# Static fill schedule: a new work budget per slot pair, a shorter softplus gap, and the next row's input transposes moved ahead of the down projection

A Trainium2 kernel in raw Bass, reviewed for correctness before it was run.

## The reference

~~~python
import numpy as np
import jax
import jax.numpy as jnp
def _softmax(x, axis=-1):
    return jax.nn.softmax(x, axis=axis)
def _gelu(x):
    return jax.nn.gelu(x, approximate=True)
def _silu(x):
    return jax.nn.silu(x)
def _sigmoid(x):
    return jax.nn.sigmoid(x)
def _layernorm(x, axis=-1, eps=1e-05):
    m = jnp.mean(x, axis=axis, keepdims=True)
    v = jnp.var(x, axis=axis, keepdims=True)
    return (x - m) / jnp.sqrt(v + eps)
def _scatter_add(tgt, idx, src, axis=0):
    return tgt.at[idx].add(src)
def _segment_sum(src, seg, n):
    return jax.ops.segment_sum(src, seg, n)
kernel_name = 'mk_sandwich_d1_jaxref_r4_19d24e'
def setup_inputs(seed: int=0):
    np.random.seed(seed)
    _w = jnp.asarray
    def _L0_attn_setup():
        import jax, jax.numpy as jnp
        import numpy as np
        D_MODEL = 256
        D_STATE = 16
        EXPAND = 2
        D_CONV = 4
        D_INNER = D_MODEL * EXPAND
        DT_RANK = 64
        BATCH = 2
        SEQLEN = 512
        def _causal_conv_silu(x, w, b):
            K = w.shape[-1]
            xc = jnp.transpose(x, (0, 2, 1))
            xc = jnp.pad(xc, ((0, 0), (0, 0), (K - 1, 0)))
            y = jax.lax.conv_general_dilated(xc, w, (1,), 'VALID', dimension_numbers=('NCH', 'OIH', 'NCH'), feature_group_count=w.shape[0])
            y = y + b[None, :, None]
            return jax.nn.silu(jnp.transpose(y, (0, 2, 1)))
        def _ssm_scan(x, dt, A, Bm, Cm, D, z):
            def step(h, inp):
                x_t, dt_t, B_t, C_t = inp
                dA = jnp.exp(dt_t[:, :, None] * A[None])
                h = dA * h + (dt_t * x_t)[:, :, None] * B_t[:, None, :]
                y = jnp.einsum('bdn,bn->bd', h, C_t) + D * x_t
                return (h, y)
            Bz, L, Di = x.shape
            h0 = jnp.zeros((Bz, Di, A.shape[1]), x.dtype)
            xs = (x.swapaxes(0, 1), dt.swapaxes(0, 1), Bm.swapaxes(0, 1), Cm.swapaxes(0, 1))
            _, ys = jax.lax.scan(step, h0, xs)
            return ys.swapaxes(0, 1) * jax.nn.silu(z)
        def _branch(x_in, z, conv_w, conv_b, xp_w, dt_w, dt_b, A_log, Dp):
            xc = _causal_conv_silu(x_in, conv_w, conv_b)
            proj = xc @ xp_w.T
            dt, Bm, Cm = jnp.split(proj, [DT_RANK, DT_RANK + D_STATE], axis=-1)
            dt = jax.nn.softplus(dt @ dt_w.T + dt_b)
            return _ssm_scan(xc, dt, -jnp.exp(A_log), Bm, Cm, Dp, z)
        key = jax.random.key(seed)
        ks = jax.random.split(key, 16)
        s = 0.02
        inp = {'u': jax.random.normal(ks[0], (BATCH, SEQLEN, D_MODEL), jnp.float32), 'in_proj_w': jax.random.normal(ks[1], (2 * D_INNER, D_MODEL), jnp.float32) * s, 'out_proj_w': jax.random.normal(ks[2], (D_MODEL, D_INNER), jnp.float32) * s, 'fwd_conv_w': jax.random.normal(ks[3], (D_INNER, 1, D_CONV), jnp.float32) * 0.1, 'fwd_conv_b': jax.random.normal(ks[4], (D_INNER,), jnp.float32) * 0.01, 'fwd_x_proj_w': jax.random.normal(ks[5], (DT_RANK + 2 * D_STATE, D_INNER), jnp.float32) * s, 'fwd_dt_w': jax.random.normal(ks[6], (D_INNER, DT_RANK), jnp.float32) * s, 'fwd_dt_b': jax.random.normal(ks[7], (D_INNER,), jnp.float32) * 0.01, 'fwd_A_log': jnp.tile(jnp.log(jnp.arange(1, D_STATE + 1, dtype=jnp.float32)), (D_INNER, 1)), 'fwd_D': jnp.ones((D_INNER,), jnp.float32), 'bwd_conv_w': jax.random.normal(ks[8], (D_INNER, 1, D_CONV), jnp.float32) * 0.1, 'bwd_conv_b': jax.random.normal(ks[9], (D_INNER,), jnp.float32) * 0.01, 'bwd_x_proj_w': jax.random.normal(ks[10], (DT_RANK + 2 * D_STATE, D_INNER), jnp.float32) * s, 'bwd_dt_w': jax.random.normal(ks[11], (D_INNER, DT_RANK), jnp.float32) * s, 'bwd_dt_b': jax.random.normal(ks[12], (D_INNER,), jnp.float32) * 0.01, 'bwd_A_log': jnp.tile(jnp.log(jnp.arange(1, D_STATE + 1, dtype=jnp.float32)), (D_INNER, 1)), 'bwd_D': jnp.ones((D_INNER,), jnp.float32)}
        return inp
    _L0_attn_in = _L0_attn_setup()
    def _L0_ffn_setup():
        import jax, jax.numpy as jnp
        import numpy as np
        DIM = 256
        HIDDEN = 768
        SCALE = 1.0 / 127.0
        def _dequant(w_int, dtype):
            return w_int.astype(dtype) * jnp.asarray(SCALE, dtype)
        key = jax.random.key(seed)
        k_x, k_g, k_u, k_d = jax.random.split(key, 4)
        x = jax.random.normal(k_x, (4, 512, DIM), dtype=jnp.float32)
        w_gate = jax.random.randint(k_g, (HIDDEN, DIM), -127, 128, dtype=jnp.int32)
        w_up = jax.random.randint(k_u, (HIDDEN, DIM), -127, 128, dtype=jnp.int32)
        w_down = jax.random.randint(k_d, (DIM, HIDDEN), -127, 128, dtype=jnp.int32)
        return {'x': x, 'w_gate': w_gate, 'w_up': w_up, 'w_down': w_down}
    _L0_ffn_in = _L0_ffn_setup()
    _d = {'L0_attn_u': _L0_attn_in['u'], 'L0_attn_in_proj_w': _L0_attn_in['in_proj_w'], 'L0_attn_out_proj_w': _L0_attn_in['out_proj_w'], 'L0_attn_fwd_conv_w': _L0_attn_in['fwd_conv_w'], 'L0_attn_fwd_conv_b': _L0_attn_in['fwd_conv_b'], 'L0_attn_fwd_x_proj_w': _L0_attn_in['fwd_x_proj_w'], 'L0_attn_fwd_dt_w': _L0_attn_in['fwd_dt_w'], 'L0_attn_fwd_dt_b': _L0_attn_in['fwd_dt_b'], 'L0_attn_fwd_A_log': _L0_attn_in['fwd_A_log'], 'L0_attn_fwd_D': _L0_attn_in['fwd_D'], 'L0_attn_bwd_conv_w': _L0_attn_in['bwd_conv_w'], 'L0_attn_bwd_conv_b': _L0_attn_in['bwd_conv_b'], 'L0_attn_bwd_x_proj_w': _L0_attn_in['bwd_x_proj_w'], 'L0_attn_bwd_dt_w': _L0_attn_in['bwd_dt_w'], 'L0_attn_bwd_dt_b': _L0_attn_in['bwd_dt_b'], 'L0_attn_bwd_A_log': _L0_attn_in['bwd_A_log'], 'L0_attn_bwd_D': _L0_attn_in['bwd_D'], 'L0_ffn_w_gate': _L0_ffn_in['w_gate'], 'L0_ffn_w_up': _L0_ffn_in['w_up'], 'L0_ffn_w_down': _L0_ffn_in['w_down']}
    _x0 = _d['L0_attn_u']
    _d['L0_attn_u'] = jax.random.normal(jax.random.fold_in(jax.random.key(seed), 1), (8, 512, 256), dtype=_x0.dtype)
    del _x0
    return _d
def reference(L0_attn_u, L0_attn_in_proj_w, L0_attn_out_proj_w, L0_attn_fwd_conv_w, L0_attn_fwd_conv_b, L0_attn_fwd_x_proj_w, L0_attn_fwd_dt_w, L0_attn_fwd_dt_b, L0_attn_fwd_A_log, L0_attn_fwd_D, L0_attn_bwd_conv_w, L0_attn_bwd_conv_b, L0_attn_bwd_x_proj_w, L0_attn_bwd_dt_w, L0_attn_bwd_dt_b, L0_attn_bwd_A_log, L0_attn_bwd_D, L0_ffn_w_gate, L0_ffn_w_up, L0_ffn_w_down):
    def _L0_attn_ref(u, in_proj_w, out_proj_w, fwd_conv_w, fwd_conv_b, fwd_x_proj_w, fwd_dt_w, fwd_dt_b, fwd_A_log, fwd_D, bwd_conv_w, bwd_conv_b, bwd_x_proj_w, bwd_dt_w, bwd_dt_b, bwd_A_log, bwd_D):
        import jax, jax.numpy as jnp
        import numpy as np
        D_MODEL = 256
        D_STATE = 16
        EXPAND = 2
        D_CONV = 4
        D_INNER = D_MODEL * EXPAND
        DT_RANK = 64
        BATCH = 2
        SEQLEN = 512
        def _causal_conv_silu(x, w, b):
            K = w.shape[-1]
            xc = jnp.transpose(x, (0, 2, 1))
            xc = jnp.pad(xc, ((0, 0), (0, 0), (K - 1, 0)))
            y = jax.lax.conv_general_dilated(xc, w, (1,), 'VALID', dimension_numbers=('NCH', 'OIH', 'NCH'), feature_group_count=w.shape[0])
            y = y + b[None, :, None]
            return jax.nn.silu(jnp.transpose(y, (0, 2, 1)))
        def _ssm_scan(x, dt, A, Bm, Cm, D, z):
            def step(h, inp):
                x_t, dt_t, B_t, C_t = inp
                dA = jnp.exp(dt_t[:, :, None] * A[None])
                h = dA * h + (dt_t * x_t)[:, :, None] * B_t[:, None, :]
                y = jnp.einsum('bdn,bn->bd', h, C_t) + D * x_t
                return (h, y)
            Bz, L, Di = x.shape
            h0 = jnp.zeros((Bz, Di, A.shape[1]), x.dtype)
            xs = (x.swapaxes(0, 1), dt.swapaxes(0, 1), Bm.swapaxes(0, 1), Cm.swapaxes(0, 1))
            _, ys = jax.lax.scan(step, h0, xs)
            return ys.swapaxes(0, 1) * jax.nn.silu(z)
        def _branch(x_in, z, conv_w, conv_b, xp_w, dt_w, dt_b, A_log, Dp):
            xc = _causal_conv_silu(x_in, conv_w, conv_b)
            proj = xc @ xp_w.T
            dt, Bm, Cm = jnp.split(proj, [DT_RANK, DT_RANK + D_STATE], axis=-1)
            dt = jax.nn.softplus(dt @ dt_w.T + dt_b)
            return _ssm_scan(xc, dt, -jnp.exp(A_log), Bm, Cm, Dp, z)
        xz = u @ in_proj_w.T
        x_in, z = jnp.split(xz, 2, axis=-1)
        y_fwd = _branch(x_in, z, fwd_conv_w, fwd_conv_b, fwd_x_proj_w, fwd_dt_w, fwd_dt_b, fwd_A_log, fwd_D)
        x_flip, z_flip = (x_in[:, ::-1, :], z[:, ::-1, :])
        y_bwd = _branch(x_flip, z_flip, bwd_conv_w, bwd_conv_b, bwd_x_proj_w, bwd_dt_w, bwd_dt_b, bwd_A_log, bwd_D)[:, ::-1, :]
        return (y_fwd + y_bwd) @ out_proj_w.T
    def _L0_ffn_ref(x, w_gate, w_up, w_down):
        import jax, jax.numpy as jnp
        import numpy as np
        DIM = 256
        HIDDEN = 768
        SCALE = 1.0 / 127.0
        def _dequant(w_int, dtype):
            return w_int.astype(dtype) * jnp.asarray(SCALE, dtype)
        wg = _dequant(w_gate, x.dtype)
        wu = _dequant(w_up, x.dtype)
        wd = _dequant(w_down, x.dtype)
        gate = jnp.einsum('bsd,hd->bsh', x, wg)
        up = jnp.einsum('bsd,hd->bsh', x, wu)
        h = jax.nn.silu(gate) * up
        return jnp.einsum('bsh,dh->bsd', h, wd)
    x = L0_attn_u
    x = x + _layernorm(_L0_attn_ref(_layernorm(x, axis=-1), L0_attn_in_proj_w, L0_attn_out_proj_w, L0_attn_fwd_conv_w, L0_attn_fwd_conv_b, L0_attn_fwd_x_proj_w, L0_attn_fwd_dt_w, L0_attn_fwd_dt_b, L0_attn_fwd_A_log, L0_attn_fwd_D, L0_attn_bwd_conv_w, L0_attn_bwd_conv_b, L0_attn_bwd_x_proj_w, L0_attn_bwd_dt_w, L0_attn_bwd_dt_b, L0_attn_bwd_A_log, L0_attn_bwd_D), axis=-1)
    x = x + _layernorm(_L0_ffn_ref(_layernorm(x, axis=-1), L0_ffn_w_gate, L0_ffn_w_up, L0_ffn_w_down), axis=-1)
    return x
_drawn_inputs = setup_inputs
def setup_inputs(seed=0):
    import zlib
    import numpy as np
    out = dict(_drawn_inputs(seed))
    spreads = {'L0_attn_fwd_D': (1.0, 0.2), 'L0_attn_bwd_D': (1.0, 0.2)}
    factors = {'L0_attn_fwd_x_proj_w': 27.996,
     'L0_attn_fwd_dt_w': 64.0,
     'L0_attn_fwd_dt_b': 64.0,
     'L0_attn_fwd_A_log': 64.0,
     'L0_attn_bwd_x_proj_w': 27.859,
     'L0_attn_bwd_dt_w': 64.0,
     'L0_attn_bwd_dt_b': 64.0,
     'L0_attn_bwd_A_log': 64.0}
    for name, (base, spread) in spreads.items():
        noise = np.random.default_rng([zlib.crc32(name.encode()), seed]).standard_normal(out[name].shape)
        drawn = base * np.exp(spread * noise) if base else spread * noise
        out[name] = jnp.asarray(drawn.astype(out[name].dtype))
    for name, factor in factors.items():
        out[name] = (out[name] * factor).astype(out[name].dtype)
    return out
~~~

## The kernel before

This version passed the check below.

Parts that the change does not touch are left out, as marked.

~~~python
from contextlib import ExitStack
import concourse.bass as bass
from concourse import mybir
F32 = mybir.dt.float32
I32 = mybir.dt.int32
ALU = mybir.AluOpType
ACT = mybir.ActivationFunctionType
P = 128
BATCH, L, D_MODEL = 8, 512, 256
D_INNER, N_STATE, DT_RANK, D_CONV = 512, 16, 64, 4
HIDDEN = 768
J = D_INNER // P
K_MODEL = D_MODEL // P
T = L // P
H = HIDDEN // P
PROJ = DT_RANK + 2 * N_STATE
BIAS_ROW = PROJ
PAD = D_CONV - 1
STEPS = 2 * N_STATE
SLOTS = STEPS * J
RING = 4
BEHIND = 0
GATE_SLOT = J + BEHIND - 1
SLOT_WORK = 1.2
DT_GAP = 6
NORM_GAP = {"norm_x1": (2, 3), "norm_in": (2, 3)}
LN_EPS = 1e-5
SCALE = 1.0 / 127.0
A_LOG_MAX = 84.0
TAIL, HERE, NEXT = -1, 0, 1
WORK = {"dt_bwd": (1, 1), "dt_fwd": (1, 1), "gated_t": (.5, 1), "out_proj": (4, 4), "z": (2, 2), "x1_t": (.5, 1),
        "gate_proj": (2, 2), "up_proj": (2, 2), "down_proj": (6, 6), "x_t": (.5, 1), "in_proj": (2, 2),
        "conv_fwd": (4, 4), "conv_bwd": (4, 4), "x_proj": (4, 4), "c_t": (.5, 1), "d_term": (2, 2)}
def several(name, whose, args, first=0):
    return [(name, k, whose, first) for k in args]
START = (
    [("norm_in", 0, HERE, 0)] + several("x_t", HERE, range(K_MODEL))
    + [(name, j, HERE, 0) for j in range(J) for name in ("in_proj", "conv_fwd")]
    + [("x_proj", 0, HERE, 0)] + several("dt_fwd", HERE, [0]) + [("c_t", 0, HERE, 0)] + several("dt_fwd", HERE, range(1, J)))
FIRST_ONLY = (
    several("conv_bwd", HERE, range(J), 2) + [("x_proj", 1, HERE, 0), ("c_t", 1, HERE, 0)]
    + [x for k in (0, 2) for x in several("dt_bwd", HERE, [k]) + several("d_term", HERE, [k]) + several("z", HERE, [k, k + 1])
       + several("dt_bwd", HERE, [k + 1]) + several("d_term", HERE, [k + 1])] + [("norm_in", 0, NEXT, 0)])
OTHERS_ONLY = (
    several("d_term", HERE, range(2, T)) + [("gate", 0, TAIL, GATE_SLOT)] + several("gated_t", TAIL, range(J), GATE_SLOT + 2)
    + [("out_proj", 0, TAIL, 0), ("x_proj", 1, HERE, 0), ("out_proj", 1, TAIL, 0), ("norm_x1", 0, TAIL, 0)]
    + several("z", HERE, range(T)) + [("c_t", 1, HERE, 0), ("dt_bwd", 0, HERE, 0)] + several("x1_t", TAIL, range(K_MODEL))
    + several("gate_proj", TAIL, range(0, 2)) + several("up_proj", TAIL, range(0, 2)) + [("dt_bwd", 1, HERE, 0)]
    + several("gate_proj", TAIL, range(2, 4)) + several("up_proj", TAIL, range(2, 4)) + [("dt_bwd", 2, HERE, 0)]
    + several("gate_proj", TAIL, range(4, 6)) + several("up_proj", TAIL, range(4, 6)) + [("norm_in", 0, NEXT, 0)]
    + [("dt_bwd", 3, HERE, 0)] + several("down_proj", TAIL, range(2)))
AFTER = (
    several("x_t", NEXT, range(K_MODEL)) + several("in_proj", NEXT, range(J)) + several("conv_fwd", NEXT, range(J))
    + [("x_proj", 0, NEXT, 0)] + [(name, j, NEXT, 0) for j in range(J) for name in ("dt_fwd", "conv_bwd")]
    + [("c_t", 0, NEXT, 0)] + several("d_term", NEXT, range(0, 2)))
LAGS = {
    "sp": {"": (4, {"gate": 0, "z": 0, "down_proj": 6})},
    "act": {"": (4, {})},
    "dve": {"stats": (0, {}), "": (2, {"gate": 0, "up_proj": 0})},
    "pool": {"sum": (6, {}), "dt": (8, {}), "": (10, {})},
}
PAIRED = {("z", k, HERE): ("z", k + 1, HERE) for k in range(0, T, 2)}
PAIRED |= {("conv_fwd", j, NEXT): ("conv_fwd", j + 1, NEXT) for j in range(0, J, 2)}
PAIRED |= {("conv_bwd", j, HERE): ("conv_bwd", j + 1, HERE) for j in range(0, J, 2)}
PAIRED |= {("gate_proj", i, TAIL): ("gate_proj", i + 1, TAIL) for i in range(0, H, 2)}
ON_VECTOR = ("out_proj", "down_proj", "up_proj")
LAYERNORMS = ("in", "attn", "x1", "ffn")
STATS = ("norm_in", "norm_x1", "out_proj", "down_proj")
def needs(name, arg):
    return {
        "in_proj": [("x_t", k) for k in range(K_MODEL)],
        "conv_fwd": [("in_proj", arg)], "conv_bwd": [("in_proj", arg)],
        "x_proj": [("conv_bwd" if arg else "conv_fwd", j) for j in range(J)],
        "c_t": [("x_proj", arg)], "dt_fwd": [("x_proj", 0)], "dt_bwd": [("x_proj", 1)],
        "d_term": [("conv_bwd", j) for j in range(J)],
        "out_proj": [("gated_t", k) for k in range(J)],
        "gate_proj": [("x1_t", k) for k in range(K_MODEL)],
        "down_proj": [("up_proj", i) for i in range(H)],
    }.get(name, [])
def place(order, on_vector):
    out, fills, done, last_dt, ready = [], [], 0.0, -DT_GAP, 0
    last = {}
    for name, arg, whose, first in order:
        if name not in WORK:
            slot = max(first, out[-1][0] + NORM_GAP[name][0] if name in NORM_GAP else 0)
            ready = slot + NORM_GAP.get(name, (0, 0))[1]
            last[name, arg, whose] = slot
            out.append((slot, name, arg, whose, 0))
            continue
        work, chunks = WORK[name]
        if name in ("x1_t", "x_t"):
            first = max(first, ready)
        if name in ("dt_fwd", "dt_bwd"):
            first = max(first, last_dt + DT_GAP)
        for use in fills[-2:-1] + [x for x in last if x[:2] in needs(name, arg) and x[2] == whose]:
            lag, by_name = LAGS["dve"][""] if use[0] in on_vector else (0, {})
            first = max(first, last[PAIRED.get(use, use)] + by_name.get(use[0], lag) + 1)
        for chunk in range(chunks):
            done = max(done, first * SLOT_WORK)
            slot = int(done / SLOT_WORK + 1e-6) // 2 * 2 + 1
            out.append((slot, name, arg, whose, chunk))
            done += work / chunks
        last[name, arg, whose] = slot
        fills.append((name, arg, whose))
        if name in ("dt_fwd", "dt_bwd"):
            last_dt = slot
    assert out[-1][0] < SLOTS, out[-1]
    lists = {"pe": sorted(out, key=lambda x: x[0])}
    for engine, lags in LAGS.items():
        mine = []
        for name, arg, whose in last:
            slot = last[PAIRED.get((name, arg, whose), (name, arg, whose)) if engine == "act" else (name, arg, whose)]
            for part, (lag, by_name) in lags.items():
                if part and name not in (STATS if part == "stats" else ("dt_fwd", "dt_bwd")):
                    continue
                mine.append((min((slot + by_name.get(name, lag)) // 2 * 2 + 1, SLOTS - 1), name, arg, whose, part))
        lists[engine] = sorted(mine, key=lambda x: x[0])
    return lists
def in_order(order):
    lists = {"pe": [(0, name, arg, whose, chunk) for name, arg, whose, _ in order for chunk in range(WORK.get(name, (0, 1))[1])]}
    for engine, lags in LAGS.items():
        lists[engine] = [(0, name, arg, whose, part) for name, arg, whose, _ in order for part in lags if not part or name in (STATS if part == "stats" else ("dt_fwd", "dt_bwd"))]
    return lists
STARTING = in_order(START)
FIRST = place(FIRST_ONLY + AFTER, (*ON_VECTOR, "d_term"))
OTHER = place(OTHERS_ONLY + AFTER, ON_VECTOR)
ENDING = in_order([x for x in OTHERS_ONLY if x[2] == TAIL])
def fill_numbers():
    order = [(0, x) for x in STARTING["pe"]]
    for it in range(BATCH):
        order += [(it + x[3], x) for x in (OTHER if it else FIRST)["pe"] if it + x[3] < BATCH]
    order += [(BATCH - 1, x) for x in ENDING["pe"]]
    fills = [(row, *x[1:3]) for row, x in order if x[1] in WORK and x[4] == 0]
    assert len(set(fills)) == len(fills)
    return {x: n for n, x in enumerate(fills)}
FILL_NUMBERS = fill_numbers()
PER_ITERATION = len([x for x in OTHER["pe"] if x[1] in WORK and x[4] == 0])
assert PER_ITERATION % 2 == 0
class Row:
    def __init__(self, number, i=None, step=0):
        self.number, self.i, self.step = number, i, step
        self.parity = number % 2
    def __add__(self, n):
        return Row(self.number + n, self.i, self.step)
    def count(self, per, more):
        fixed = per * self.number + more
        if self.i is None:
            return fixed if fixed > 0 else None
        return self.i * (per * self.step) + fixed
    def first(self):
        return self.i is None and self.number == 0
    def last(self):
        return self.i is None and self.number == BATCH - 1
    def index(self):
        return self.number if self.i is None else self.i * self.step + self.number
class Fill:
    def __init__(self, row, name, arg):
        self.row = row
        self.number = FILL_NUMBERS[row.number, name, arg]
        self.bank = self.number % 2
    def later(self, per_iteration):
        return 0 if self.row.i is None else self.row.i * (per_iteration * self.row.step)
    def filled(self):
        return self.later(PER_ITERATION) + (self.number + 1)
    def emptied(self, after=1):
        half = self.number // 2 + after
        return self.later(PER_ITERATION // 2) + half if half > 0 else None
def wait(eng, semaphore, value):
    if value is not None:
        eng.wait_ge(semaphore, value)
def walk(eng, engine, unit, piece, drain):
    def iteration(row, lists, following):
        for slot in range(SLOTS):
            unit(row, slot)
            for _, name, arg, whose, part in (x for x in lists[engine] if x[0] == slot):
                if whose != NEXT or following:
                    piece(row + whose, name, arg, part)
    def pieces(row, lists):
        for _, name, arg, _, part in lists[engine]:
            piece(row, name, arg, part)
    pieces(Row(0), STARTING)
    iteration(Row(0), FIRST, True)
    with eng.Fori(0, (BATCH - 2) // 2) as i:
        iteration(Row(1, i, 2), OTHER, True)
        iteration(Row(2, i, 2), OTHER, True)
    iteration(Row(BATCH - 1), OTHER, False)
    drain(Row(BATCH - 1))
    pieces(Row(BATCH - 1), ENDING)
def build(nc, a, out):
    ctx = ExitStack()
    with ctx:
        def sb(name, shape, dt=F32):
            return ctx.enter_context(nc.sbuf_tensor(name, shape, dt))
        def sem(name):
            return ctx.enter_context(nc.semaphore(name))
        decay = ctx.enter_context(nc.psum_tensor("decay", [P, RING, L], F32))
        h_t = ctx.enter_context(nc.psum_tensor("h_t", [P, 2, D_INNER], F32))
        banks = ctx.enter_context(nc.psum_tensor("banks", [P, 2, 512], F32))
        w_in = sb("w_in", [P, K_MODEL, 2 * D_INNER])
        w_conv = sb("w_conv", [P, 2, J, D_CONV])
        b_conv = sb("b_conv", [P, 2, J])
        conv_diag = sb("conv_diag", [P, 2, J, D_CONV, P])
        w_skip = sb("w_skip", [P, 2, J])
        skip_diag = sb("skip_diag", [P, 2, J, P])
        w_xproj = sb("w_xproj", [P, 2, J, PROJ])
        w_dt = sb("w_dt", [PROJ + 1, 2, D_INNER])
        a_neg = sb("a_neg", [P, 2, J, N_STATE])
        w_out = sb("w_out", [P, J, D_MODEL])
        w_gate = sb("w_gate", [P, K_MODEL, HIDDEN])
        w_up = sb("w_up", [P, K_MODEL, HIDDEN])
        w_down = sb("w_down", [P, H, D_MODEL])
        ident = sb("ident", [P, P])
        eps = sb("eps", [P, 1])
        marker = sb("marker", [P, 1])
        x = sb("x", [P, T, D_MODEL])
        x1 = sb("x1", [P, T, D_MODEL])
        normed_t = sb("normed_t", [P, K_MODEL, L])
        stats = sb("stats", [P, T, 6])
        mean_vars = {k: sb(f"mean_var_{k}", [P, T, 2]) for k in LAYERNORMS}
        log_vars = {k: sb(f"log_var_{k}", [P, T]) for k in LAYERNORMS}
        rstds = {k: sb(f"rstd_{k}", [P, T]) for k in LAYERNORMS}
        shifts = sb("shifts", [P, T])
        x_in = sb("x_in", [P, J, L + 2 * PAD])
        xc = sb("xc", [P, 2, J, L])
        proj = sb("proj", [PROJ + 1, 2, L])
        c_nat = sb("c_nat", [P, 2, 2, T, N_STATE])
        sp_e = sb("sp_e", [P, L])
        sp_log = sb("sp_log", [P, L])
        sp_w = sb("sp_w", [P, L])
        sp_relu = sb("sp_relu", [P, L])
        dt = sb("dt", [P, 2, J, L])
        dtx = sb("dtx", [P, 2, J, L])
        b_wide = sb("b_wide", [P, RING, L])
        drive = sb("drive", [P, RING, L])
        h = sb("h", [P, 2, J, L])
        acc = sb("acc", [P, 2, T, D_INNER])
        z = sb("z", [P, T, D_INNER])
        hidden = sb("hidden", [P, H, L])
        gated_t = hidden[:, 0:J, :]
        normed = hidden[:, J:H, :].rearrange("p i (t d) -> p (i t) d", d=D_MODEL)
        gate_i32 = acc[:, :, :, :].rearrange("p a t d -> p (a t d)")[:, 0:K_MODEL * HIDDEN].bitcast(I32)
        up_i32 = acc[:, :, :, :].rearrange("p a t d -> p (a t d)")[:, K_MODEL * HIDDEN:2 * K_MODEL * HIDDEN].bitcast(I32)
        down_i32 = hidden[:, :, :].rearrange("p a b -> p (a b)")[:, 0:H * D_MODEL].bitcast(I32)
        b_rows = nc.dram_tensor("b_rows", (2, 2, N_STATE, L), F32, kind="Internal").ap()
        w_in_loaded, w_conv_loaded, w_rest_loaded, w_int_loaded = map(sem, ("w_in_loaded", "w_conv_loaded", "w_rest_loaded", "w_int_loaded"))
        ident_zeroed, ident_made, consts_made = map(sem, ("ident_zeroed", "ident_made", "consts_made"))
        rows_made, diag_made = map(sem, ("rows_made", "diag_made"))
        a_min, a_exp, a_made, int_cast = map(sem, ("a_min", "a_exp", "a_made", "int_cast"))
        x_loaded, x1_loaded, out_stored = map(sem, ("x_loaded", "x1_loaded", "out_stored"))
        decay_made, drive_made, scan_made = map(sem, ("decay_made", "drive_made", "scan_made"))
        reset_made = sem("reset_made")
        h_t_made, acc_made = map(sem, ("h_t_made", "acc_made"))
        b_wide_loaded = [sem(f"b_wide_loaded{k}") for k in range(RING)]
        b_stored = [sem(f"b_stored{r}") for r in range(2)]
        bank_filled = sem("bank_filled")
        bank_emptied = [sem(f"bank_emptied{k}") for k in range(2)]
        correction_made, exp_made, log_made, one_plus_made = map(sem, ("correction_made", "exp_made", "log_made", "one_plus_made"))
        softplus_summed, dt_made, dtx_made = map(sem, ("softplus_summed", "dt_made", "dtx_made"))
        gated = sem("gated")
        sig_made = sem("sig_made")
        ln = {k: {e: sem(f"ln_{k}_{e}") for e in ("stats", "mean", "log", "rstd", "normed", "shift", "added")} for k in LAYERNORMS}
        BANK = lambda f: banks[:, f.bank, :]
        def emptied(eng, row, *needs, free=None):
            for k in range(2):
                uses = [f for f in (Fill(row, name, arg) for name, arg in needs) if f.bank == k]
                if free is not None and free.bank == k:
                    wait(eng, bank_emptied[k], free.emptied(after=0))
                elif uses:
                    eng.wait_ge(bank_emptied[k], max(uses, key=lambda f: f.number).emptied())
        block = ctx.enter_context(nc.Block())
        @block.sync
        def _(sp):
            def load_x(row):
                number = row.index()
                if not row.first():
                    sp.wait_ge(bank_filled, Fill(row + -1, "x_t", K_MODEL - 1).filled())
                sp.dma_start(x[:, :, :], a["u"][bass.ds(number, 1)].rearrange("b (t p) d -> p (b t) d", p=P)).then_inc(x_loaded, 16)
            def load_x1(row):
                number = row.index()
                wait(sp, out_stored, row.count(32, 0))
                sp.dma_start(x1[:, :, :], a["u"][bass.ds(number, 1)].rearrange("b (t p) d -> p (b t) d", p=P)).then_inc(x1_loaded, 16)
            def load_b(row, step):
                r, n = divmod(step, N_STATE)
                if n == 0 and row.i is None:
                    sp.wait_ge(b_stored[r], row.count(16, 16))
                wait(sp, drive_made, row.count(SLOTS, J * (step - RING + 1)))
                sp.dma_start(b_wide[:, step % RING, :], b_rows[row.parity, r, n:n + 1, :].partition_broadcast(P)
                             ).then_inc(b_wide_loaded[step % RING], 16)
            sp.dma_start(x[:, :, :], a["u"][0:1].rearrange("b (t p) d -> p (b t) d", p=P)).then_inc(x_loaded, 16)
            sp.dma_start(w_in[:, :, :], a["in_proj_w"].rearrange("(k p) n -> p k n", p=P)).then_inc(w_in_loaded, 16)
            for r, d in enumerate(("fwd", "bwd")):
                sp.dma_start(w_xproj[:, r, :, :], a[f"{d}_x_proj_w"].rearrange("(j p) n -> p j n", p=P)).then_inc(w_rest_loaded, 16)
                sp.dma_start(w_dt[0:DT_RANK, r, :], a[f"{d}_dt_w"]).then_inc(w_rest_loaded, 16)
                sp.dma_start(w_dt[BIAS_ROW:BIAS_ROW + 1, r, :], a[f"{d}_dt_b"].rearrange("(o n) -> o n", o=1)).then_inc(w_rest_loaded, 16)
            sp.dma_start(w_out[:, :, :], a["out_proj_w"].rearrange("(j p) n -> p j n", p=P)).then_inc(w_rest_loaded, 16)
            def unit(row, slot):
                step, j = divmod(slot, J)
                if j == 0 and step == 0:
                    load_b(row, 0)
                    load_b(row, 1)
                    load_b(row, 2)
                if j == 0 and step + 3 < STEPS:
                    load_b(row, step + 3)
            def piece(row, name, arg, part):
# ... lines 305 to 311 left out
                if name == "z" and arg == 0 and not row.last():
                    load_x(row + 1)
                if name == "down_proj":
                    number = row.index()
                    sp.wait_ge(ln["ffn"]["added"], row.count(2, arg + 1))
# ... lines 317 to 321 left out
        def _(pool):
# ... lines 323 to 346 left out
            def piece(row, name, arg, part):
                if name not in ("dt_fwd", "dt_bwd"):
                    return
                r = int(name == "dt_bwd")
                made = row.count(2 * J, J * r + arg + 1)
                if part == "sum":
# ... lines 353 to 365 left out
        def _(act):
            for r, d in enumerate(("fwd", "bwd")):
# ... lines 368 to 370 left out
                act.dma_start(a_neg[:, r, :, :], a[f"{d}_A_log"].rearrange("(j p) n -> p j n", p=P)).then_inc(w_conv_loaded, 16)
            act.dma_start(gate_i32.rearrange("p (k n) -> p k n", k=K_MODEL), a["w_gate"].rearrange("(k p) n -> p k n", p=P)).then_inc(w_int_loaded, 16)
            act.dma_start(up_i32.rearrange("p (k n) -> p k n", k=K_MODEL), a["w_up"].rearrange("(k p) n -> p k n", p=P)).then_inc(w_int_loaded, 16)
            act.dma_start(down_i32.rearrange("p (i n) -> p i n", i=H), a["w_down"].rearrange("(i p) n -> p i n", p=P)).then_inc(w_int_loaded, 16)
            act.wait_ge(consts_made, 1)
# ... lines 376 to 405 left out
            def piece(row, name, arg, part):
                if name in ("norm_in", "norm_x1"):
                    rstd_of(name[5:], row.count(1, 1), slice(0, T))
                elif name in ("out_proj", "down_proj"):
                    rstd_of("attn" if name == "out_proj" else "ffn", row.count(2, arg + 1), slice(2 * arg, 2 * arg + 2))
                elif name in ("x_t", "x1_t"):
                    f, done = read_bank(row, name, arg)
                    act.activation(normed_t[:, arg, :], BANK(f), ACT.Copy).then_inc(done, 1)
                elif name == "in_proj":
                    f, done = read_bank(row, name, arg)
                    act.activation(x_in[:, arg, PAD:PAD + L], BANK(f), ACT.Copy).then_inc(done, 1)
                elif name in ("conv_fwd", "conv_bwd"):
                    r = int(name == "conv_bwd")
                    use_table("silu")
                    wait(act, dtx_made, row.count(2 * J, -J + J * r))
                    f, done = read_bank(row, name, arg)
                    act.activation(xc[:, r, arg, :], BANK(f), ACT.Silu, bias=b_conv[:, r, arg:arg + 1]).then_inc(done, 1)
                elif name == "x_proj":
                    wait(act, b_stored[arg], row.count(16, 0))
                    f, done = read_bank(row, name, arg)
                    act.activation(proj[0:PROJ, arg, :], banks[0:PROJ, f.bank, :], ACT.Copy).then_inc(done, 1)
                elif name == "c_t":
                    wait(act, acc_made, row.count(SLOTS, -SLOTS))
                    f, done = read_bank(row, name, arg)
                    act.activation(c_nat[:, row.parity, arg, :, :],
                                   banks[:, f.bank, 0:T * PROJ].rearrange("p (t c) -> p t c", t=T)[:, :, DT_RANK + N_STATE:PROJ],
                                   ACT.Copy).then_inc(done, 1)
                elif name == "d_term" and not row.first():
                    f, done = read_bank(row, name, arg)
                    act.activation(acc[:, row.parity, arg, :], BANK(f), ACT.Copy).then_inc(done, 1)
                elif name in ("dt_fwd", "dt_bwd"):
                    r = int(name == "dt_bwd")
                    made = row.count(2 * J, J * r + arg + 1)
                    use_table("exp")
                    wait(act, dt_made, row.count(2 * J, J * r + arg))
                    f, done = read_bank(row, name, arg)
                    act.activation(sp_relu[:, :], BANK(f), ACT.Relu)
                    act.activation(sp_e[:, :], BANK(f), ACT.Abs).then_inc(done, 1)
                    act.wait_ge(done, f.emptied())
                    act.activation(sp_e[:, :], sp_e[:, :], ACT.Exp, scale=-1.0).then_inc(exp_made, 1)
                    act.wait_ge(exp_made, made)
                    act.activation(sp_w[:, :], sp_e[:, :], ACT.Copy, bias=1.0).then_inc(one_plus_made, 1)
                    act.activation(sp_log[:, :], sp_e[:, :], ACT.Ln, bias=1.0).then_inc(log_made, 1)
                elif name == "z":
                    wait(act, gated, row.count(T, 0))
                    use_table("silu")
                    f, done = read_bank(row, name, arg)
                    act.activation(z[:, arg, :], BANK(f), ACT.Silu).then_inc(done, 1)
                elif name == "gated_t":
                    f, done = read_bank(row, name, arg)
                    act.activation(gated_t[:, arg, :], BANK(f), ACT.Copy).then_inc(done, 1)
                elif name == "gate_proj":
                    use_table("silu")
                    f, done = read_bank(row, name, arg)
                    act.activation(hidden[:, arg, :], BANK(f), ACT.Silu, scale=SCALE).then_inc(done, 1)
            walk(act, "act", unit, piece, lambda row: None)
        @block.tensor
        def _(pe):
# ... lines 464 to 470 left out
            def unit(row, slot):
                step, j = divmod(slot, J)
                if step:
                    transpose_step(row, step - 1, j)
                elif not row.first():
                    transpose_step(row + -1, STEPS - 1, j)
            def drain(row):
# ... lines 478 to 483 left out
            def piece(row, name, arg, chunk):
                if name not in WORK:
                    return
                chunks = WORK[name][1]
                f = Fill(row, name, arg)
                if chunk == 0:
                    emptied(pe, row, *needs(name, arg), free=f)
                    if row.first() and name == "conv_fwd":
                        pe.wait_ge(diag_made, 1)
                    if row.first() and name == "x_proj":
                        pe.wait_ge(w_rest_loaded, 16 * 7)
                def products(pairs, into=None, span=None):
                    into = BANK(f) if into is None else into
                    lo, hi = span or (0, len(pairs))
                    for k in range(lo, hi):
                        last = pe.matmul(into, *pairs[k], start=(k == 0), stop=(k == len(pairs) - 1))
                    return last
                def share(n):
                    return chunk * n // chunks, (chunk + 1) * n // chunks
                if name in ("x_t", "x1_t"):
                    pe.wait_ge(ln["in" if name == "x_t" else "x1"]["normed"], row.count(1, 1))
                    source = x if name == "x_t" else normed
                    for t in range(T):
                        last = pe.transpose(banks[:, f.bank, t * P:(t + 1) * P], source[:, t, arg * P:(arg + 1) * P], ident[:, :])
                elif name == "in_proj":
                    last = products([(w_in[:, k, arg * P:(arg + 1) * P], normed_t[:, k, :]) for k in range(K_MODEL)], span=share(K_MODEL))
                elif name in ("conv_fwd", "conv_bwd"):
                    taps = x_in[:, arg, :]
                    last = products([(conv_diag[:, 0, arg, tap, :], taps[:, tap:tap + L]) if name == "conv_fwd" else
                                     (conv_diag[:, 1, arg, tap, :], taps[:, 2 * PAD - tap:2 * PAD - tap + L])
                                     for tap in range(D_CONV)], span=share(D_CONV))
                elif name == "x_proj":
                    last = products([(w_xproj[:, arg, j, :], xc[:, arg, j, :]) for j in range(J)], banks[0:PROJ, f.bank, :], share(J))
                elif name == "c_t":
                    for t in range(T):
                        last = pe.transpose(banks[:, f.bank, t * PROJ:(t + 1) * PROJ], proj[0:PROJ, arg, t * P:(t + 1) * P], ident[0:PROJ, 0:PROJ])
                elif name in ("dt_fwd", "dt_bwd"):
                    r = int(name == "dt_bwd")
                    last = products([(w_dt[:, r, arg * P:(arg + 1) * P], proj[:, r, :])])
                elif name == "d_term":
                    for j in range(*share(J)):
                        last = products([(xc[:, r, j, arg * P:(arg + 1) * P], skip_diag[:, r, j, :]) for r in range(2)],
                                        banks[:, f.bank, j * P:(j + 1) * P])
                elif name == "z":
                    last = products([(normed_t[:, k, arg * P:(arg + 1) * P], w_in[:, k, D_INNER:2 * D_INNER]) for k in range(K_MODEL)], span=share(K_MODEL))
                elif name == "gated_t":
                    pe.wait_ge(gated, row.count(T, T))
                    for t in range(T):
                        last = pe.transpose(banks[:, f.bank, t * P:(t + 1) * P], acc[:, row.parity, t, arg * P:(arg + 1) * P], ident[:, :])
                elif name in ("gate_proj", "up_proj"):
                    w = w_gate if name == "gate_proj" else w_up
                    last = products([(w[:, k, arg * P:(arg + 1) * P], normed_t[:, k, :]) for k in range(K_MODEL)], span=share(K_MODEL))
                elif name in ("out_proj", "down_proj"):
                    source, w, n = (gated_t, w_out, J) if name == "out_proj" else (hidden, w_down, H)
                    lo, hi = share(2 * n)
                    for k in range(2):
                        t, span = 2 * arg + k, (max(lo - k * n, 0), min(hi - k * n, n))
                        if span[0] < span[1]:
                            last = products([(source[:, i, t * P:(t + 1) * P], w[:, i, :]) for i in range(n)],
                                            banks[:, f.bank, k * D_MODEL:(k + 1) * D_MODEL], span)
                if chunk == chunks - 1:
                    last.then_inc(bank_filled, 1)
            walk(pe, "pe", unit, piece, drain)
        @block.vector
        def _(dve):
            dve.memset(proj[BIAS_ROW:BIAS_ROW + 1, :, :], 1.0)
            dve.memset(w_dt[DT_RANK:PROJ, :, :], 0.0).then_inc(rows_made, 1)
            dve.wait_ge(w_conv_loaded, 16 * 8)
            dve.tensor_scalar(a_neg[:, :, :, :], a_neg[:, :, :, :], A_LOG_MAX, None, ALU.min).then_inc(a_min, 1)
            def weights():
                dve.wait_ge(ident_made, 1)
# ... lines 555 to 567 left out
            def scan(row, slot):
# ... lines 569 to 572 left out
                if n == 0:
                    first = 0 if r == 0 else L - 1
                    dve.memset(decay[:, bank:bank + 2, first:first + 1], 0.0).then_inc(reset_made, 1)
                    dve.wait_ge(reset_made, row.count(J, (J * r + j) // 2 + 1))
                dve.wait_ge(drive_made, row.count(SLOTS, slot + 2))
# ... lines 578 to 584 left out
            def accumulate(row, step, t):
                r, n = divmod(step, N_STATE)
                number = J * step + t
                if row.first():
                    first_row_sums[0] = number + 1
                    if number == 0:
                        dve.wait_ge(int_cast, 1)
                if n == 0:
                    emptied(dve, row, ("c_t", r), *([("d_term", t)] if step == 0 and not row.first() else []))
                dve.wait_ge(h_t_made, row.count(SLOTS, number + 1))
                summed, c = acc[:, row.parity, t, :], c_nat[:, row.parity, r, t, n:n + 1]
                if step == 0 and row.first():
                    dve.tensor_scalar(summed, h_t[:, number % 2, :], c, None, ALU.mult).then_inc(acc_made, 1)
                    return
# ... lines 599 to 602 left out
            def unit(row, slot):
# ... lines 604 to 606 left out
                if step >= 0:
                    accumulate(row, step, t)
                elif not row.first():
                    accumulate(row + -1, STEPS + step, t)
            def drain(row):
# ... lines 612 to 627 left out
            def piece(row, name, arg, part):
                if name == "norm_in":
                    if part == "stats":
                        dve.wait_ge(x_loaded, row.count(16, 16))
# ... lines 632 to 635 left out
                    if row.i is None and row.number == 0:
                        weights()
                elif name == "d_term" and row.first():
                    f = Fill(row, name, arg)
                    dve.wait_ge(bank_filled, f.filled())
                    dve.wait_ge(acc_made, first_row_sums[0])
                    dve.tensor_tensor(acc[:, 0, arg, :], acc[:, 0, arg, :], BANK(f), ALU.add).then_inc(bank_emptied[f.bank], 1)
                    dve.wait_ge(bank_emptied[f.bank], f.emptied())
                elif name in ("dt_fwd", "dt_bwd"):
                    r = int(name == "dt_bwd")
                    made = row.count(2 * J, J * r + arg + 1)
                    dve.wait_ge(one_plus_made, made)
                    dve.scalar_tensor_tensor(out=sp_w[:, :], in0=sp_w[:, :], scalar=1.0, in1=sp_e[:, :], op0=ALU.subtract, op1=ALU.subtract
                                             ).then_inc(correction_made, 1)
                elif name == "gate":
                    emptied(dve, row, *[("z", t) for t in range(T)])
                    dve.wait_ge(acc_made, row.count(SLOTS, SLOTS))
                    for t in range(T):
                        dve.tensor_tensor(acc[:, row.parity, t, :], acc[:, row.parity, t, :], z[:, t, :], ALU.mult).then_inc(gated, 1)
                elif name in ("out_proj", "down_proj"):
                    kind = "attn" if name == "out_proj" else "ffn"
                    count = row.count(2, arg + 1)
# ... lines 658 to 678 left out
                elif name == "norm_x1":
# ... lines 680 to 683 left out
                    normalise("x1", row.count(1, 1), x1, normed).then_inc(ln["x1"]["normed"], 1)
                elif name == "up_proj":
                    f = Fill(row, name, arg)
                    dve.wait_ge(bank_filled, f.filled())
                    emptied(dve, row, ("gate_proj", arg))
                    dve.scalar_tensor_tensor(out=hidden[:, arg, :], in0=BANK(f), scalar=SCALE * SCALE, in1=hidden[:, arg, :],
                                             op0=ALU.mult, op1=ALU.mult).then_inc(bank_emptied[f.bank], 1)
            walk(dve, "dve", unit, piece, drain)
_NAMES = {
# ... lines 693 to 699 left out
_TRANSPOSED = ("in_proj_w", "out_proj_w", "fwd_x_proj_w", "bwd_x_proj_w", "fwd_dt_w", "bwd_dt_w", "w_gate", "w_up", "w_down")
_CHANNELS = ("fwd_conv_w", "fwd_conv_b", "fwd_D", "bwd_conv_w", "bwd_conv_b", "bwd_D")
def kernel(**inputs):
# ... lines 703 to 708 left out
    for name, given in _NAMES.items():
# ... lines 710 to 716 left out
        args[name] = nc.dram_tensor(f"in_{name}", v.shape, _mybir.dt.from_np(v.dtype), kind="ExternalInput").ap()
    out = nc.dram_tensor("out", (BATCH, L, D_MODEL), _mybir.dt.float32, kind="ExternalOutput").ap()
# ... lines 719 to 722 left out
~~~

## The change

The kernel hides its projections, convolutions and FFN matmuls as "fills" between the 128 scan slots of each batch row. The change replaces the continuous work clock in `place` with a budget of `PAIR_WORK` units per pair of slots, of which at most `CARRIED` may roll over, so that the tensor engine's load is spread evenly over the row. `DT_GAP` drops to 4 so that the slower pacing still fits. `dt_bwd` 3 and the next row's `norm_in` and `x_t` move earlier, so that `in_proj` no longer waits for the transposes after `down_proj`.

~~~diff
--- before.py
+++ after.py
@@ -20,10 +20,11 @@
 SLOTS = STEPS * J
 RING = 4
 BEHIND = 0
 GATE_SLOT = J + BEHIND - 1
-SLOT_WORK = 1.2
-DT_GAP = 6
+PAIR_WORK = 2
+CARRIED = 1
+DT_GAP = 4
 NORM_GAP = {"norm_x1": (2, 3), "norm_in": (2, 3)}
 LN_EPS = 1e-5
 SCALE = 1.0 / 127.0
 A_LOG_MAX = 84.0
@@ -39,19 +40,20 @@
     + [("x_proj", 0, HERE, 0)] + several("dt_fwd", HERE, [0]) + [("c_t", 0, HERE, 0)] + several("dt_fwd", HERE, range(1, J)))
 FIRST_ONLY = (
     several("conv_bwd", HERE, range(J), 2) + [("x_proj", 1, HERE, 0), ("c_t", 1, HERE, 0)]
     + [x for k in (0, 2) for x in several("dt_bwd", HERE, [k]) + several("d_term", HERE, [k]) + several("z", HERE, [k, k + 1])
-       + several("dt_bwd", HERE, [k + 1]) + several("d_term", HERE, [k + 1])] + [("norm_in", 0, NEXT, 0)])
+       + several("dt_bwd", HERE, [k + 1]) + several("d_term", HERE, [k + 1])] + [("norm_in", 0, NEXT, 0)]
+    + several("x_t", NEXT, range(K_MODEL)))
 OTHERS_ONLY = (
     several("d_term", HERE, range(2, T)) + [("gate", 0, TAIL, GATE_SLOT)] + several("gated_t", TAIL, range(J), GATE_SLOT + 2)
     + [("out_proj", 0, TAIL, 0), ("x_proj", 1, HERE, 0), ("out_proj", 1, TAIL, 0), ("norm_x1", 0, TAIL, 0)]
     + several("z", HERE, range(T)) + [("c_t", 1, HERE, 0), ("dt_bwd", 0, HERE, 0)] + several("x1_t", TAIL, range(K_MODEL))
     + several("gate_proj", TAIL, range(0, 2)) + several("up_proj", TAIL, range(0, 2)) + [("dt_bwd", 1, HERE, 0)]
     + several("gate_proj", TAIL, range(2, 4)) + several("up_proj", TAIL, range(2, 4)) + [("dt_bwd", 2, HERE, 0)]
-    + several("gate_proj", TAIL, range(4, 6)) + several("up_proj", TAIL, range(4, 6)) + [("norm_in", 0, NEXT, 0)]
-    + [("dt_bwd", 3, HERE, 0)] + several("down_proj", TAIL, range(2)))
+    + several("gate_proj", TAIL, range(4, 6)) + [("dt_bwd", 3, HERE, 0), ("norm_in", 0, NEXT, 0)] + several("up_proj", TAIL, range(4, 6))
+    + several("x_t", NEXT, range(K_MODEL)) + several("down_proj", TAIL, range(2)))
 AFTER = (
-    several("x_t", NEXT, range(K_MODEL)) + several("in_proj", NEXT, range(J)) + several("conv_fwd", NEXT, range(J))
+    several("in_proj", NEXT, range(J)) + several("conv_fwd", NEXT, range(J))
     + [("x_proj", 0, NEXT, 0)] + [(name, j, NEXT, 0) for j in range(J) for name in ("dt_fwd", "conv_bwd")]
     + [("c_t", 0, NEXT, 0)] + several("d_term", NEXT, range(0, 2)))
 LAGS = {
     "sp": {"": (4, {"gate": 0, "z": 0, "down_proj": 6})},
@@ -77,9 +79,9 @@
         "gate_proj": [("x1_t", k) for k in range(K_MODEL)],
         "down_proj": [("up_proj", i) for i in range(H)],
     }.get(name, [])
 def place(order, on_vector):
-    out, fills, done, last_dt, ready = [], [], 0.0, -DT_GAP, 0
+    out, fills, slot_now, room, last_dt, ready = [], [], 1, PAIR_WORK, -DT_GAP, 0
     last = {}
     for name, arg, whose, first in order:
         if name not in WORK:
             slot = max(first, out[-1][0] + NORM_GAP[name][0] if name in NORM_GAP else 0)
@@ -95,12 +97,13 @@
         for use in fills[-2:-1] + [x for x in last if x[:2] in needs(name, arg) and x[2] == whose]:
             lag, by_name = LAGS["dve"][""] if use[0] in on_vector else (0, {})
             first = max(first, last[PAIRED.get(use, use)] + by_name.get(use[0], lag) + 1)
         for chunk in range(chunks):
-            done = max(done, first * SLOT_WORK)
-            slot = int(done / SLOT_WORK + 1e-6) // 2 * 2 + 1
+            while first > slot_now or work / chunks > room:
+                slot_now, room = slot_now + 2, PAIR_WORK + min(room, CARRIED)
+            room -= work / chunks
+            slot = slot_now
             out.append((slot, name, arg, whose, chunk))
-            done += work / chunks
         last[name, arg, whose] = slot
         fills.append((name, arg, whose))
         if name in ("dt_fwd", "dt_bwd"):
             last_dt = slot
~~~

## The check

The check is the build for the chip, then a run in the instruction-level simulator with its race detector on. The run must end, and the outputs must be finite and agree with the reference within bounds. The ways it can end:

A. it passes
B. a data race: two accesses to the same memory (SBUF, PSUM or DRAM) that nothing orders, a PSUM bank conflict among them
C. a semaphore race: a wait that different increments can meet, or an increment or clear that is not ordered with a wait and can change what the wait sees
D. deadlock or hang: instructions wait on each other for ever, whether the build finds the cycle, the simulator stops, or the run times out
E. NaN or inf turns up in an output or on the way
F. wrong values: finite, but they differ from the reference by more than the check allows
G. a read of memory that was never written or still holds another tile's data, or an access out of bounds
H. the build refuses the kernel: no space, an operand or instruction that the hardware rules do not allow, or a check of the builder such as low-precision accumulation
I. the chip stops the program with an error

## The review, before the run

No arithmetic changes. What can break is the build's assert, the deadlines between engines, buffer reuse and the fill numbers.

**Does the schedule fit?** The work in `OTHER` sums to 121 units, and 64 pairs give 128. Every chunk costs at most 1, so the new `while` loop ends. Slots placed by hand for `OTHER`:
- `out_proj` ends at 11 and 19, and `z` at 21, 23, 25, 27.
- `dt_bwd` falls at 29, 39, 49, 55; `up_proj` 4 and 5 at 55 and 57.
- `x_t` is at 61, `down_proj` ends at 67 and 73, `in_proj` ends at 75 to 81, `conv_fwd` at 85 to 97.
- `x_proj` 0 ends at 101, `dt_fwd` at 103, 107, 111, 117, `conv_bwd` 3 at 121, `d_term` at 123 and 125.

The last slot is 125, so `assert out[-1][0] < SLOTS` holds with one pair to spare. Lost budget is 4.5 units plus 0.5 left over, which matches 63 × 2 − 121. `FIRST` carries 94 units and ends well before 128.

**Fill numbers in the loop.** `x_t` of NEXT leaves the suffix shared by `FIRST` and `OTHER`. It now sits just before `in_proj` in `FIRST`, but two fills earlier in `OTHER`. For `Row(1, i, 2)` with i ≥ 1, the wait `Fill(row + -1, "x_t", K_MODEL - 1).filled()` in `load_x` is therefore 2 too high. It asks for `down_proj` 1 of the previous iteration, which is filled long before this row's `z`. The error is on the safe side.

The `gate` wait on `z` for `Row(0, i, 2)` likewise lands on `up_proj` 4 and 5, which are later than the true `z` fills and already emptied. `c_t` 0, `conv_bwd` and `d_term` 0 and 1 stay in the common suffix and keep exact numbers. `PER_ITERATION` is 56, which is even. The last row skips NEXT both in the numbering and in `walk`.

**`normed_t`.** The next row's `x_t` overwrites it before `down_proj`. Its last readers are `up_proj` 4 and 5, which precede `x_t` on the tensor engine. ACT waits for that later `bank_filled` count, so this is ordered. `z` had finished with it before `x1_t`.

**`x`.** `load_x` is issued at SP slot 21. DVE takes stats at 57 and normalises at 59; the transpose at 61 waits for `ln["in"]["normed"]`.

**Banks.** Each fill waits for `free.emptied(after=0)`. `up_proj` 5 reuses the bank of `dt_bwd` 3 (ACT slot 59), and `down_proj` 0 reuses that of `x_t` 0 (ACT 65). An ACT piece at s+4 needs scans only up to s, so no cycle forms. Accumulation groups stay contiguous within a bank.

**Softplus buffers with the gap at 4.** ACT starts the next one at p+8 after `wait(act, dt_made, ...)`. Pool makes that `dt` at p+8, which needs the scan of p+4, issued at DVE p+3. The next DVE correction is at p+6, so the chain closes. At p+10 the stable sort puts `dtx` of one before `sum` of the next.

**`dt_bwd` deadline, the place that deserves the least trust.** `dt_bwd` 3 moves from slot 53 to 55, so Pool's `dtx` piece moves from 63 to 65. Backward drives start at slot 64, and by slot number channel block 3 is used at 67. The piece precedes units 66 and 67, so a per-block wait, or one per pair, is met. A Pool unit that demanded all four blocks at slot 64 would deadlock. That unit is not shown. The counts per `arg`, one `drive_made` per slot and the scan in pairs all point to per-block waits. `dt` itself is made at 63, early enough for ACT.

**End of row.** `dt_fwd` 3 finishes its `dtx` at 127, `c_t` 0 is copied at 125, and `d_term` 0 and 1 are copied at 127. All come before their uses in slots 0 to 5 of the next row.

**Other buffers.** `hidden`, `acc`, `x1`, `proj` and `xc` keep their order of writer and reader. `ENDING` keeps its order too.

Chances: A 0.76, B 0.04, C 0.02, D 0.11, E 0.01, F 0.02, G 0.01, H 0.02, I 0.01.

Forecast: A

## The result

The version passed the check.

## An earlier try

An earlier version of this change deadlocked:

~~~text
DeadlockException: Deadlock detected!
simulate(): machine quiescent with 6 timeline(s) still parked — deadlock:
  core 0 I-10592: parked on SemWait { wait: SyncWait { sync_type: semaphore, id: 116, ant_name: Some("decay_made"), wait_mode: sem_ge_reg, wait_value: None, wait_reg: Some("DVE_tmp_10589") }, receive_overhead_ns: 7 }
  core 0 I-10594: parked on DeviceAcquire { device: Engine { engine: DVE, component: WAIT_STAGE }, role: OTHER, parts: DeviceParts { mask: 65535, mode: 0 } }
  core 0 I-1063: parked on SemWait { wait: SyncWait { sync_type: semaphore, id: 137, ant_name: Some("dtx_made"), wait_mode: sem_ge_reg, wait_value: None, wait_reg: Some("Pool_tmp_1060") }, receive_overhead_ns: 8 }
  core 0 I-253: parked on SemWait { wait: SyncWait { sync_type: semaphore, id: 117, ant_name: Some("drive_made"), wait_mode: sem_ge_reg, wait_value: None, wait_reg: Some("SP_tmp_250") }, receive_overhead_ns: 0 }
  core 0 I-2774: parked on SemWait { wait: SyncWait { sync_type: semaphore, id: 136, ant_name: Some("dt_made"), wait_mode: sem_ge_reg, wait_value: None, wait_reg: Some("Activation_tmp_2763") }, receive_overhead_ns: 4 }
[cut]
~~~

From that version to this one:

~~~diff
--- before.py
+++ after.py
@@ -17,19 +17,19 @@
 BIAS_ROW = PROJ
 PAD = D_CONV - 1
 STEPS = 2 * N_STATE
 SLOTS = STEPS * J
 RING = 4
 BEHIND = 0
 GATE_SLOT = J + BEHIND - 1
 PAIR_WORK = 2
 CARRIED = 1
-DT_GAP = 6
+DT_GAP = 4
 NORM_GAP = {"norm_x1": (2, 3), "norm_in": (2, 3)}
 LN_EPS = 1e-5
 SCALE = 1.0 / 127.0
 A_LOG_MAX = 84.0
 TAIL, HERE, NEXT = -1, 0, 1
 WORK = {"dt_bwd": (1, 1), "dt_fwd": (1, 1), "gated_t": (.5, 1), "out_proj": (4, 4), "z": (2, 2), "x1_t": (.5, 1),
         "gate_proj": (2, 2), "up_proj": (2, 2), "down_proj": (6, 6), "x_t": (.5, 1), "in_proj": (2, 2),
         "conv_fwd": (4, 4), "conv_bwd": (4, 4), "x_proj": (4, 4), "c_t": (.5, 1), "d_term": (2, 2)}
 def several(name, whose, args, first=0):
@@ -43,20 +43,20 @@
     + [x for k in (0, 2) for x in several("dt_bwd", HERE, [k]) + several("d_term", HERE, [k]) + several("z", HERE, [k, k + 1])
        + several("dt_bwd", HERE, [k + 1]) + several("d_term", HERE, [k + 1])] + [("norm_in", 0, NEXT, 0)]
     + several("x_t", NEXT, range(K_MODEL)))
 OTHERS_ONLY = (
     several("d_term", HERE, range(2, T)) + [("gate", 0, TAIL, GATE_SLOT)] + several("gated_t", TAIL, range(J), GATE_SLOT + 2)
     + [("out_proj", 0, TAIL, 0), ("x_proj", 1, HERE, 0), ("out_proj", 1, TAIL, 0), ("norm_x1", 0, TAIL, 0)]
     + several("z", HERE, range(T)) + [("c_t", 1, HERE, 0), ("dt_bwd", 0, HERE, 0)] + several("x1_t", TAIL, range(K_MODEL))
     + several("gate_proj", TAIL, range(0, 2)) + several("up_proj", TAIL, range(0, 2)) + [("dt_bwd", 1, HERE, 0)]
     + several("gate_proj", TAIL, range(2, 4)) + several("up_proj", TAIL, range(2, 4)) + [("dt_bwd", 2, HERE, 0)]
-    + several("gate_proj", TAIL, range(4, 6)) + [("norm_in", 0, NEXT, 0)] + several("up_proj", TAIL, range(4, 6))
-    + several("x_t", NEXT, range(K_MODEL)) + [("dt_bwd", 3, HERE, 0)] + several("down_proj", TAIL, range(2)))
+    + several("gate_proj", TAIL, range(4, 6)) + [("dt_bwd", 3, HERE, 0), ("norm_in", 0, NEXT, 0)] + several("up_proj", TAIL, range(4, 6))
+    + several("x_t", NEXT, range(K_MODEL)) + several("down_proj", TAIL, range(2)))
 AFTER = (
     several("in_proj", NEXT, range(J)) + several("conv_fwd", NEXT, range(J))
     + [("x_proj", 0, NEXT, 0)] + [(name, j, NEXT, 0) for j in range(J) for name in ("dt_fwd", "conv_bwd")]
     + [("c_t", 0, NEXT, 0)] + several("d_term", NEXT, range(0, 2)))
 LAGS = {
     "sp": {"": (4, {"gate": 0, "z": 0, "down_proj": 6})},
     "act": {"": (4, {})},
     "dve": {"stats": (0, {}), "": (2, {"gate": 0, "up_proj": 0})},
     "pool": {"sum": (6, {}), "dt": (8, {}), "": (10, {})},
~~~

## Which parts matter

Each of these was run through the same check:

- the change without its part at lines 50 to 53 (from `+ several("gate_proj", TAIL, range(4, 6)) + several("up_proj", TAIL, r`) of the kernel before: was refused by the build ("AssertionError:  /   line 139, in <module>: FILL_NUMBERS = fill_numbers() /   line 137, in fill_numbers: assert len(set(fills)) == len(fills)")

## Why

The pass rests on the order `place` produces. Slots below are counted by hand from the printed code.

**Deadline of the backward `dt`.** On Pool, `LAGS` puts `dt_bwd`'s parts at +6, +8 and +10 slots. `walk` runs `unit(row, slot)` before the pieces of that slot. Backward steps start at slot 64, so by slot number channel block 3 is first used at slot 67.

In this version `gate_proj` 5 ends at 53, so `dt_bwd` 3 lands at 55. Its last Pool piece is at 65, ahead of units 66 and 67.

The earlier try put `dt_bwd` 3 behind `up_proj` 4 and 5 and `x_t`, so it landed at 61. Its Pool parts then fell at 67, 69 and 71. In Pool's code the unit for slot 67 comes first and the slot-71 piece later.

The tool shows an instruction with register `Pool_tmp_1060` parked on `dtx_made`. This fits Pool waiting in an earlier unit for its own later piece. ACT's park on `dt_made`, DVE's on `decay_made` and SP's on `drive_made` fit as consequences. The Pool unit is left out, so the exact wait is inferred. The two runs show that a last piece at 65 is in time and that a schedule with it at 71 hangs. By count, a `dt_bwd` 3 at 57 would put that piece at 67, after unit 67 (not run).

**Why `DT_GAP` dropped as well.** In the earlier try the gap does not decide the slot of `dt_bwd` 3. The bank rule on `fills[-2:-1]`, applied to `x_t` 0 at 59, asks for 60 and gives 61. With the new order and a gap of 6, `dt_bwd` 3 still lands at 55. However, `dt_fwd` would land at 103, 109, 115 and 121, and the last `d_term` chunk at 129. That fails `assert out[-1][0] < SLOTS` (not run). With a gap of 4 they land at 103, 107, 111 and 117, and the last chunk is at 125.

**One copy of `x_t` per row.** `x_t` left `AFTER` and entered both `FIRST_ONLY` and `OTHERS_ONLY`. With the edit at lines 50 to 53 undone, `AFTER` keeps `x_t` while `FIRST_ONLY` also has it, so `FIRST` holds it twice. The build refuses this at `assert len(set(fills)) == len(fills)`. That run tests this coupling only and says nothing of the `dt_bwd` order.

**Fill numbers in the loop.** `PER_ITERATION` is 56, which is even, so banks keep their parity. `x_t` of the next row now sits directly before `in_proj` in `FIRST` but two fills further ahead in `OTHER`. From the second loop trip on, `Fill(row + -1, "x_t", K_MODEL - 1).filled()` is two too high where `row + -1` is an odd row. It asks for `down_proj` 1 of the previous iteration, filled long before SP's slot 21. An error the other way would make this wait too weak to show by itself that the transposes had read `x` before `load_x` overwrites it; whether other waits would still order them was not run.

**`normed_t`.** The tensor engine issues `up_proj` 4 and 5 at 55 and 57 and `x_t` at 61. ACT copies into `normed_t` after the later `bank_filled` count. `x_t` ahead of `up_proj` 5 would have broken this (not run).

**Banks.** `up_proj` 5 reuses the bank of `dt_bwd` 3. The tensor engine waits on `free.emptied(after=0)`, which ACT meets in its slot 59.

Not settled: how `PAIR_WORK` and `CARRIED` behave separately, whether a gap below 4 would hold, and whether the schedule is faster.

## On a chip

The simulator ran one timing of the engines, and nothing shown measures this schedule on a chip or says that it is faster there. The Trainium skill's page on ScalarE activation LUTs gives `exp` a measured error of up to 165 ULP. Whether the margin to the reference survives that is open.

## The review in hindsight

The forecast was right. The step that decided it was "`dt_bwd` 3 moves from slot 53 to 55, so Pool's `dtx` piece moves from 63 to 65 … The piece precedes units 66 and 67". The review named this deadline as the place of least trust and gave deadlock the largest chance after a pass.

The earlier try hung in a way that fits the same deadline, with the piece at 71. The review read the Pool wait as per block or per pair from the counts, since the unit itself is left out. The pass agrees with that reading.

It also worked the shifted `x_t` and `z` fill numbers out to the fills they land on, and placed the last chunk at 125.

One thing is thin. It checked that a gap of 4 is safe for the softplus buffers but did not count what a gap of 6 would do under the new order. The last chunk would be at 129, so the smaller gap is needed for the row to fit.

## What to carry to other kernels

When a static schedule moves work between engines, compute for each result the slot of its last producing piece and of its first use, in the program of the engine that waits. A producer placed after its own engine's wait for that result can never run; the earlier try fits this, with its last piece at 71 against a first use, by slot number, at 67.

When an item moves out of a list that several schedules share, check that each schedule still holds it exactly once. Then check every count derived from its position, and in which direction it errs.
